# A change to a kernel

A Trainium2 kernel in raw Bass. Each change is traced through the code before it is run; then its result is given, and at the end why.

## The inputs

From the reference program:

~~~python
kernel_name = 'mk_prb_d1_jaxref_r8_9b9305'
~~~

The reference program's inputs, by name, type and shape:

~~~text
L0_attn_X: float32 [2, 1024, 256]
L0_attn_W_in: float32 [768, 256]
L0_attn_b_in: float32 [768]
L0_attn_W_out: float32 [256, 256]
L0_attn_b_out: float32 [256]
L0_ffn_gate_w: float32 [64, 256]
L0_ffn_gate_up_proj: float32 [64, 256, 192]
L0_ffn_down_proj: float32 [64, 96, 256]
L0_ffn_shared_gate_w: float32 [192, 256]
L0_ffn_shared_up_w: float32 [192, 256]
L0_ffn_shared_down_w: float32 [256, 192]
~~~

## The kernel

This version passes the check below. Parts that the changes do not touch are left out, as marked.

~~~python
from contextlib import ExitStack
import concourse.bass as bass
from concourse import mybir
F32 = mybir.dt.float32
F32R = mybir.dt.float32r
U32 = mybir.dt.uint32
I32 = mybir.dt.int32
ALU = mybir.AluOpType
ACT = mybir.ActivationFunctionType
AX_X = mybir.AxisListType.X
P = 128
D = 256
KD = D // P
T = 2048
NT = T // P
NG = 4
TG = NT // NG
GT = TG * P
SEQ_TILES = NT // 2
ROT = D // 2
E = 64
TOPK = 6
CAP = 64
I = 96
SI = 2 * I
NP = E // 2
NW = 3
ROW = D + E
# ... lines 29 to 31 left out
GATE0 = SH0 + 2 * SI
WCOLS = GATE0 + E
EPS = 1e-5
# ... lines 35 to 45 stand in the diff
B_H = 1
B_EO = 2
B_HT = 3
B_QK = (4, 5)
B_V = 6
B_A = 7
B_SH = (4, 5, 6)
B_SHD = 7
# ... lines 54 to 69 stand in the diff
          cos_t, sin_t, out, rows, sums):
# ... lines 71 to 83 stand in the diff
        def sb(name, shape, dt=F32):
            return ctx.enter_context(nc.sbuf_tensor(name, shape, dt))
        def sem(name):
            return ctx.enter_context(nc.semaphore(name))
        x = sb("x", [P, NT, D])
        scores = sb("scores", [P, NT, E])
# ... lines 90 to 102 left out
        ident = sb("ident", [P, P])
        ones = sb("ones", [P, P], F32R)
        bias_hl = sb("bias_hl", [P, QKV + D], F32R)
        cos = sb("cos", [P, SEQ_TILES, ROT])
        sin = sb("sin", [P, SEQ_TILES, ROT])
        stats = sb("stats", [P, NT, 6])
        mv = sb("mv", [P, NT, 2])
        var = sb("var", [P, NT])
        rstd = sb("rstd", [P, NT])
        minus_half = sb("minus_half", [P, TG])
        kconst_i = sb("kconst_i", [P, NT], I32)
        kconst = sb("kconst", [P, NT])
# ... lines 115 to 117 left out
        best = sb("best", [P, NT, 8])
        best_sh = sb("best_sh", [P, TG, 8])
# ... lines 120 to 124 left out
        cand = sb("cand", [P, CAP])
        other = sb("other", [E, CAP])
        slots = sb("slots", [E, 2, CAP])
# ... lines 128 to 136 left out
        rot_q = sb("rot_q", [P, 2, ROT])
        rot_k = sb("rot_k", [P, 2, ROT])
# ... lines 139 to 154 left out
        hid = sb("hid", [P, I])
# ... lines 156 to 162 left out
        key = woA[:, :, :, :].rearrange("p s k d -> p (s k d)").rearrange("p (j h e) -> p j h e", h=2, e=E)
        keyT = eo[:, :, :].rearrange("p r d -> p (r d)")
        ps = ctx.enter_context(nc.psum_tensor("ps", [P, 8, 512], F32))
        x_in = [sem(f"x_in{g}") for g in range(NG)]
# ... lines 167 to 175 left out
        vconst_ok = sem("vconst_ok")
# ... lines 177 to 181 left out
        resid_ok = sem("resid_ok")
        chunk_ok = sem("chunk_ok")
        hi_ok = sem("hi_ok")
        lo_ok = sem("lo_ok")
# ... lines 186 to 191 left out
        scores_ok = sem("scores_ok")
        xn_out = [sem(f"xn_out{g}") for g in range(NG)]
        scores_out = sem("scores_out")
# ... lines 195 to 197 left out
        qkv_copied = sem("qkv_copied")
        v_copied = sem("v_copied")
        qrot_ok = sem("qrot_ok")
        kv_ok = sem("kv_ok")
# ... lines 202 to 212 left out
        shd_ok = sem("shd_ok")
        shadd_ok = sem("shadd_ok")
# ... lines 215 to 219 left out
        gu_in = [sem(f"gu_in{r}") for r in range(NW)]
        dn_in = [sem(f"dn_in{r}") for r in range(NW)]
# ... lines 222 to 233 left out
        sum_in = [sem(f"sum_in{g}") for g in range(NT // PART)]
# ... lines 235 to 238 left out
        def tiles(g):
            return range(TG * g, TG * g + TG)
        def logits(t):
            j = t % TG
            return ps[:, B_LOGITS[t // TG % 2], E * j:E * j + E]
        def w_cols(n):
            return slice(2 * P * n, min(2 * P * n + 2 * P, GATE0))
        def rotate(eng, done, a, tmp, c, s):
            pairs = a[:, 0:ROT].rearrange("p (h two) -> p h two", two=2)
            done(eng.tensor_tensor(tmp[:, 0, :], a[:, 0:ROT], c, ALU.mult))
# ... lines 249 to 262 stand in the diff
            for g in range(NG):
                sp.dma_start(x[:, TG * g:TG * g + TG, :], x_d[:, TG * g:TG * g + TG, :]).then_inc(x_in[g], 16)
            sp.dma_start(w_raw[:, 0:6, :], W_in.rearrange("(n p) d -> p n d", p=P)).then_inc(win_in, 16)
            for b, n in ((b_in, 0), (b_out, QKV)):
                for r in (0, 32):
                    sp.dma_start(bias[r:r + 1, n:n + b.shape[0]], b.rearrange("(a n) -> a n", a=1)).then_inc(bias_in, 16)
            def weights(i):
                if i >= NW:
                    sp.wait_ge(up_ok, i - NW + 1)
                sp.dma_start(gu[:, i % NW, :, :, :],
                             gate_up[2 * i:2 * i + 2].rearrange("e (p k) n -> p e k n", k=KD)).then_inc(gu_in[i % NW], 16)
                if i >= NW:
                    sp.wait_ge(down_ok, i - NW + 1)
                sp.dma_start(dn[:, i % NW, :, :], down[2 * i:2 * i + 2].rearrange("e i d -> i e d")).then_inc(dn_in[i % NW], 16)
            sums_p = sums.rearrange("(p n) d -> p n d", p=P)
            share = 2 * SUMROWS // P // 3
            for g in range(NG):
                sp.wait_ge(xn_ok, TG * g + TG)
                sp.dma_start(rows_d[:, TG * g:TG * g + TG, 0:D], xn[:, TG * g:TG * g + TG, :]).then_inc(xn_out[g], 16)
                if g == 0:
                    sp.dma_start(cos[:, :, :], cos_t.rearrange("(n p) d -> p n d", p=P)).then_inc(table_in, 16)
                    sp.dma_start(sin[:, :, :], sin_t.rearrange("(n p) d -> p n d", p=P)).then_inc(table_in, 16)
                elif g == 1:
                    sp.dma_start(w_raw[:, 8, :], sh_gate[0:P, :]).then_inc(sh_in, 16)
                    sp.dma_start(w_raw[0:SI - P, 9, :], sh_gate[P:SI, :]).then_inc(sh_in, 16)
                    sp.dma_start(w_raw[SI - P:P, 9, :], sh_up[P:SI, :]).then_inc(sh_in, 16)
                    sp.dma_start(w_raw[:, 10, :], sh_up[0:P, :]).then_inc(sh_in, 16)
# ... lines 290 to 303 stand in the diff
            sums_d = sums.rearrange("(s r) d -> s r d", s=2)
            for n in range(NT // PART):
                part = slice(PART * P * n, PART * P * n + PART * P)
                sp.dma_start(q[:, PART * n:PART * n + PART, :],
                             sums_d[0, part, :].rearrange("(n p) d -> p n d", p=P)).then_inc(sum_in[n], 16)
                if n >= 4:
                    sp.wait_ge(total_ok, n - 3)
                sp.dma_start(w_raw[:, PART * (n % 4):PART * (n % 4) + PART, :],
                             sums_d[1, part, :].rearrange("(n p) d -> p n d", p=P)).then_inc(sum_in[n], 16)
            sp.wait_ge(out_done, 16 * NT // PART)
        @block.gpsimd
        def _(pool):
            steps = [0]
            def done(ins):
                steps[0] += 1
                ins.then_inc(gstep, 1)
                pool.wait_ge(gstep, steps[0])
            done(pool.memset(ident[:, :], 0.0))
            pool.affine_select(out=ident[:, :], in_=ident[:, :], compare_op=ALU.not_equal, fill=1.0, base=0,
                               pattern=[[-1, P]], channel_multiplier=1).then_inc(ident_ok, 1)
            pool.wait_ge(ident_ok, 1)
            done(pool.memset(minus_half[:, :], -0.5))
            done(pool.memset(base[0:P // 2, :], float(T)))
            done(pool.memset(base[P // 2:P, :], float(T + SUMROWS)))
            done(pool.iota(kconst_i[:, :], pattern=[[-P, NT]], base=T, channel_multiplier=-1))
            done(pool.iota(cpart_i[0:P // 2, :], pattern=[[0, 1]], base=0, channel_multiplier=1))
            pool.iota(cpart_i[P // 2:P, :], pattern=[[0, 1]], base=0, channel_multiplier=1).then_inc(iota_ok, 1)
            pool.wait_ge(iota_ok, 1)
            def rstds(g):
                pool.wait_ge(var_ok, g + 1)
                s = slice(TG * g, TG * g + TG)
                pool.tensor_tensor(rstd[:, s], var[:, s], minus_half[:, :], ALU.pow).then_inc(rstd_ok, 1)
            def residual(g):
                pool.wait_ge(xn_ok, TG * g + TG)
                s = slice(TG * g, TG * g + TG)
                pool.tensor_tensor(x[:, s, :], x[:, s, :], xn[:, s, :], ALU.add).then_inc(resid_ok, 1)
            def group_scores(g):
                pool.wait_ge(exp_ok, TG * g + TG)
                pool.wait_ge(einv_ok, g + 1)
                s = slice(TG * g, TG * g + TG)
                pool.tensor_tensor(scores[:, s, :], expo[:, g % 2, :, :],
                                   einv[:, s].unsqueeze(2).to_broadcast([P, TG, E]), ALU.mult).then_inc(scores_ok, 1)
            def weight_low(n, c):
                pool.wait_ge(hi_ok, number[c] + 1)
# ... lines 348 to 353 left out
                else:
                    st = stage.rearrange("p (k m) -> p k m", k=2)
                    done(pool.tensor_tensor(sdT_lo[:, 0, :], st[:, 0, :], sdT_hi[:, 0, :].bitcast(F32), ALU.subtract))
                    pool.tensor_tensor(sdT_lo[0:SI - P, 1, :], st[0:SI - P, 1, :],
                                       sdT_hi[0:SI - P, 1, :].bitcast(F32), ALU.subtract).then_inc(wlo_ok, 1)
            def inverse_norm(t):
                pool.wait_ge(qkv_copied, t + 1)
                done(pool.tensor_scalar(ssm[:, t:t + 1], ss[:, t:t + 1], 1e-24, None, ALU.max))
                pool.tensor_tensor(rnorm[:, t:t + 1], ssm[:, t:t + 1], minus_half[:, 0:1], ALU.pow).then_inc(rnorm_ok, 1)
            n_low = 0
            for g in range(NG):
                rstds(g)
# ... lines 366 to 372 stand in the diff
                    n_low += 1
                elif c[0] == "qkv":
# ... lines 375 to 382 stand in the diff
                    pool.wait_ge(wsl_ok, 2 * (i - 3))
                pool.indirect_dma_start(gx[:, i % 4, :], None, rows[:, :],
                                        bass.IndirectOffsetOnAxis(ap=from_row[:, i:i + 1], axis=0),
                                        bounds_check=T - 1, oob_is_err=False).then_inc(gx_in[i % 4], 16)
            pool.wait_ge(index_ok, 1)
            for g in range(NG):
                pool.wait_ge(xn_out[g], 16)
# ... lines 390 to 408 stand in the diff
            def qkv_copy(t):
                act.wait_ge(qkv_ok, t + 1)
                bank = ps[:, B_QK[t % 2], :]
                act.wait_ge(xn_out[t // TG], 16)
                act.wait_ge(resid_ok, t // TG + 1)
                act.activation(q[:, t, :], bank[:, 0:D], ACT.Copy)
                if t >= 3:
                    act.wait_ge(kv_ok, t - 2)
                act.activation(k[:, t % 3, :], bank[:, D:2 * D], ACT.Copy)
                act.activation(v[:, t % 3, :], ps[:, B_V, 0:D], ACT.Copy).then_inc(v_copied, 1)
                if t:
                    act.wait_ge(qkv_copied, t)
                act.activation(ksq[:, :], bank[:, D:2 * D], ACT.Square,
                               accum_out=ss[:, t:t + 1]).then_inc(qkv_copied, 1)
            n_low = 0
# ... lines 424 to 430 stand in the diff
                                   ACT.Copy).then_inc(hi_ok, 1)
                elif c[0] == "x":
                    g, kd = c[1] // 2, c[1] % 2
                    act.activation(xT_hi[:, kd, GT * g:GT * g + GT], bank, ACT.Copy).then_inc(hi_ok, 1)
                elif c[0] == "w":
# ... lines 436 to 439 left out
                    act.activation(w_stage[:, n_low % 2, 0:KD * m], bank[:, 0:KD * m], ACT.Copy)
                    act.activation(wT_hi[:, :, cols], bank[:, 0:KD * m].rearrange("p (k m) -> p k m", k=KD),
                                   ACT.Copy).then_inc(hi_ok, 1)
                    n_low += 1
                elif c[0] == "sd":
                    act.wait_ge(wlo_ok, n_low - 1)
                    b2 = bank.rearrange("p (k m) -> p k m", k=2)
# ... lines 447 to 450 left out
                    act.activation(sdT_hi[0:SI - P, 1, :], b2[0:SI - P, 1, :], ACT.Copy).then_inc(hi_ok, 1)
                    n_low += 1
                elif c[0] == "wo":
# ... lines 454 to 460 stand in the diff
                    for j in range(TG):
                        t = TG * g + j
# ... lines 463 to 469 stand in the diff
                if i >= 2:
                    act.wait_ge(up_ok, i - 1)
                act.activation(gxT[:, i % 2, :, :], ps[:, B_GXT, 0:D].rearrange("p (k c) -> p k c", k=KD),
                               ACT.Copy).then_inc(gxT_ok, 1)
            def silu(i):
# ... lines 475 to 477 left out
                act.activation(sg[:, :], ps[:, B_H, 0:I], ACT.Silu).then_inc(sg_ok, 1)
# ... lines 479 to 481 left out
            for i in range(NP):
                if i + 2 < NP:
# ... lines 484 to 487 left out
                act.activation(hidT[:, :], ps[0:I, B_HT, 0:P], ACT.Copy).then_inc(hidT_ok, 1)
                if i + 1 < NP:
                    silu(i + 1)
# ... lines 491 to 497 stand in the diff
                            act.wait_ge(shid_ok, 2 * g)
                        act.activation(sh_sg[:, 0, :], ps[:, B_SH[0], :], ACT.Silu).then_inc(silu_ok, 1)
                        act.activation(sh_sg[0:SI - P, 1, :], ps[0:SI - P, B_SH[1], :], ACT.Silu).then_inc(silu_ok, 1)
                        act.wait_ge(shid_ok, 2 * g + 1)
                        if g:
                            act.wait_ge(shd_ok, 2 * g)
# ... lines 504 to 506 left out
                    elif f[0] == "qt":
# ... lines 508 to 511 left out
                        act.activation(qT_hi[:, t % 2, :, :], ps[:, B_QT[t % 2], 0:D].rearrange("p (k c) -> p k c", k=KD),
                                       ACT.Copy).then_inc(qhi_ok, 1)
            for n in range(NT // PART):
                act.wait_ge(total_ok, n + 1)
                act.dma_start(out_d[:, PART * n:PART * n + PART, :], x[:, PART * n:PART * n + PART, :]).then_inc(out_done, 16)
            act.wait_ge(out_done, 16 * NT // PART)
# ... lines 518 to 520 left out
        def _(pe):
            def a_sum(t):
                pe.wait_ge(kv_ok, t + 1)
                pe.wait_ge(rnorm_ok, t + 1)
                for h in range(KD):
                    mm = pe.matmul(ps[:, B_A, 2 * (t // SEQ_TILES) + h:2 * (t // SEQ_TILES) + h + 1],
                                   kv[:, t % 3, P * h:P * h + P], rnorm[:, t:t + 1],
                                   start=(t == 0 and h == 0), stop=(t == NT - 1), skip_group_check=True)
                mm.then_inc(a_ok, 1)
            def project(t):
                if t == 0:
# ... lines 532 to 538 stand in the diff
                        pe.wait_ge(v_copied, t)
                    mms = [(ones[:, :], bias_hl[:, cols])]
                    mms += [(a[:, kd, P * t:P * t + P], b[:, kd, cols])
                            for kd in range(KD) for a, b in passes(xT_hi, xT_lo, wT_hi, wT_lo)]
                    for m, (a, b) in enumerate(mms):
                        mm = pe.matmul(o, a, b, start=(m == 0), stop=(m == len(mms) - 1))
                mm.then_inc(qkv_ok, 1)
# ... lines 546 to 559 stand in the diff
                    tr.then_inc(chunk_ok, 1)
                elif c[0] == "x":
                    g, kd = c[1] // 2, c[1] % 2
                    for j, t in enumerate(tiles(g)):
                        pe.wait_ge(xn_ok, t + 1)
                        tr = pe.transpose(bank[:, P * j:P * j + P], xn[:, t, P * kd:P * kd + P], ident[:, :])
                    tr.then_inc(chunk_ok, 1)
                elif c[0] == "w":
                    pe.wait_ge(*((win_in, 16) if c[1] < 3 else (sh_in, 64)))
                    blocks = (w_cols(c[1]).stop - w_cols(c[1]).start) // P
                    for b in range(blocks):
                        for kd in range(KD):
                            src = 2 * c[1] + b if c[1] < 3 else 2 * c[1] + b + 2
                            at = P * (blocks * kd + b)
                            tr = pe.transpose(bank[:, at:at + P], w_raw[:, src, P * kd:P * kd + P], ident[:, :])
                    tr.then_inc(chunk_ok, 1)
                elif c[0] == "sd":
                    pe.wait_ge(sd_in, 16)
                    for b in range(2):
                        pe.transpose(bank[:, P * b:P * b + P], sd_raw[:, b, 0:P], ident[:, :])
                        tr = pe.transpose(bank[0:SI - P, D + P * b:D + P * b + P], sd_raw[:, b, P:SI], ident[:, :])
                    tr.then_inc(chunk_ok, 1)
                elif c[0] == "wo":
                    pe.wait_ge(wout_in, 16)
                    for kd in range(KD):
                        for b in range(2):
                            at = P * (2 * kd + b)
                            tr = pe.transpose(bank[:, at:at + P], w_raw[:, 6 + b, P * kd:P * kd + P], ident[:, :])
                    tr.then_inc(chunk_ok, 1)
                elif c[0] == "key":
                    pe.wait_ge(marked_ok, NG)
                    for j in range(4):
                        tr = pe.transpose(bank[:, P * j:P * j + P],
                                          key[:, 4 * c[1] + j, :, :].rearrange("p h e -> p (h e)"), ident[:, :])
                    tr.then_inc(chunk_ok, 1)
                elif c[0] == "logits":
                    g = c[1]
                    n = number[("x", 2 * g + 1)]
                    pe.wait_ge(hi_ok, n + 1)
                    pe.wait_ge(lo_ok, lows(n + 1))
                    if g >= 2:
                        pe.wait_ge(shifted_ok, TG * (g - 1))
                    for t in tiles(g):
                        o = logits(t)
                        mms = [(a[:, kd, P * t:P * t + P], b[:, kd, GATE0:WCOLS])
                               for kd in range(KD) for a, b in passes(xT_hi, xT_lo, wT_hi, wT_lo)]
# ... lines 606 to 612 stand in the diff
                         ident[0:E, 0:E]).then_inc(slotsT_ok, 1)
            def gx_transposes(i):
                pe.wait_ge(gx_in[i % 4], 16 * (i // 4 + 1))
                if i:
                    pe.wait_ge(gxT_ok, i)
                for kd in range(KD):
                    tr = pe.transpose(ps[:, B_GXT, 0:D][:, P * kd:P * kd + P], gx[:, i % 4, kd:D:KD], ident[:, :])
                tr.then_inc(gtr_ok, 1)
            def shared_up(g, b):
                if g and b == 0:
                    pe.wait_ge(shid_ok, 2 * g)
                cols = slice(SH0 + P * b, SH0 + P * b + P)
                mms = [(w[:, kd, cols], xx[:, kd, GT * g:GT * g + GT])
                       for kd in range(KD) for w, xx in passes(wT_hi, wT_lo, xT_hi, xT_lo)]
                for m, (a, r) in enumerate(mms):
                    mm = pe.matmul(ps[:, B_SH[b], :], a, r, start=(m == 0), stop=(m == len(mms) - 1))
                mm.then_inc(shup_ok, 1)
            def shared_down(t2):
                g = t2 // 2
                pe.wait_ge(shhi_ok, 2 * g + 2)
                pe.wait_ge(shlo_ok, 2 * g + 2)
                if t2:
                    pe.wait_ge(shadd_ok, t2)
                else:
                    pe.wait_ge(woa_ok, 2)
                for half in range(2):
                    j = 2 * (t2 % 2) + half
                    mms = [(a[0:n, kt, P * j:P * j + P], b[0:n, kt, :])
                           for kt, n in ((0, P), (1, SI - P)) for a, b in passes(sh_hi, sh_lo, sdT_hi, sdT_lo)]
                    for m, (a, b) in enumerate(mms):
                        mm = pe.matmul(ps[:, B_SHD, D * half:D * half + D], a, b, start=(m == 0), stop=(m == len(mms) - 1))
                mm.then_inc(shd_ok, 1)
            def q_transposes(t):
                pe.wait_ge(qrot_ok, t + 1)
                pe.wait_ge(shid_ok, 2 * NG)
                if t >= 2:
                    pe.wait_ge(qhi_ok, t - 1)
                    pe.wait_ge(qlo_ok, t - 1)
                for kd in range(KD):
                    tr = pe.transpose(ps[:, B_QT[t % 2], 0:D][:, P * kd:P * kd + P], q[:, t, P * kd:P * kd + P], ident[:, :])
                tr.then_inc(qt_ok, 1)
            def dense(t):
                pe.wait_ge(qlo_ok, t + 1)
                if t == 0:
                    pe.wait_ge(shadd_ok, NT // 2)
                if t >= 2:
                    pe.wait_ge(dadd_ok, t - 1)
                s = t // SEQ_TILES
                mms = [(ones[:, :], bias_hl[:, QKV:QKV + D])]
                mms += [(a[:, t % 2, kd, :], b[:, s, kd, :])
                        for kd in range(KD) for a, b in passes(qT_hi, qT_lo, woA_hi, woA_lo)]
                for m, (a, b) in enumerate(mms):
                    mm = pe.matmul(ps[:, B_OUT[t % 2], 0:D], a, b, start=(m == 0), stop=(m == len(mms) - 1))
                mm.then_inc(dense_ok, 1)
            pe.wait_ge(hi_ok, len(chunks))
            pe.wait_ge(index_ok, 1)
            def up(i):
                pe.wait_ge(gxT_ok, i + 1)
                pe.wait_ge(gu_in[i % NW], 16 * (i // NW + 1))
                if i:
                    pe.wait_ge(hid_ok, i)
                for kd in range(KD):
                    for e in range(2):
                        mm = pe.matmul(ps[CAP * e:CAP * e + CAP, B_H, 0:2 * I], gxT[:, i % 2, kd, CAP * e:CAP * e + CAP],
                                       gu[:, i % NW, e, kd, :], start=(kd == 0), stop=(kd == KD - 1))
                mm.then_inc(up_ok, 1)
            gx_transposes(0)
            up(0)
            gx_transposes(1)
            for i in range(NP):
                if i + 2 < NP:
# ... lines 684 to 687 left out
                pe.transpose(ps[0:I, B_HT, 0:P], hid[:, :], ident[:, :]).then_inc(ht_ok, 1)
                if i + 1 < NP:
                    up(i + 1)
                for f in FILL[i]:
                    if f[0] == "qkv":
                        project(f[1])
                    elif f[0] == "scale":
                        pe.wait_ge(qkv_copied, NT)
                        for t in range(NT - LAG, NT):
                            a_sum(t)
                    elif f[0] == "up":
                        shared_up(f[1], f[2])
                    elif f[0] == "down":
                        shared_down(f[1])
                    elif f[0] == "qt":
# ... lines 703 to 705 left out
                if i == NP - 1:
                    dense(NT - 1)
                pe.wait_ge(hidT_ok, i + 1)
                pe.wait_ge(dn_in[i % NW], 16 * (i // NW + 1))
                if i:
                    pe.wait_ge(eo_ok, i)
                for e in range(2):
                    mm = pe.matmul(ps[CAP * e:CAP * e + CAP, B_EO, 0:D], hidT[:, CAP * e:CAP * e + CAP],
                                   dn[:, i % NW, e, :], start=True, stop=True)
                mm.then_inc(down_ok, 1)
        @block.vector
        def _(dve):
            steps = [0]
            def step(ins):
                steps[0] += 1
                ins.then_inc(vstep, 1)
                return steps[0]
            def done(ins):
                dve.wait_ge(vstep, step(ins))
            def layer_stats(g):
                dve.wait_ge(x_in[g], 16)
                for t in tiles(g):
                    n = step(dve.bn_stats(stats[:, t, :], x[:, t, :]))
                dve.wait_ge(vstep, n)
                for t in tiles(g):
                    n = step(dve.bn_aggr(mv[:, t, :], stats[:, t, :]))
                dve.wait_ge(vstep, n)
                dve.tensor_scalar(var[:, TG * g:TG * g + TG], mv[:, TG * g:TG * g + TG, 1], EPS, None,
                                  ALU.add).then_inc(var_ok, 1)
            def normalise(g):
                dve.wait_ge(rstd_ok, g + 1)
                for t in tiles(g):
                    dve.tensor_scalar(xn[:, t, :], x[:, t, :], mv[:, t, 0:1], rstd[:, t:t + 1],
# ... lines 739 to 745 stand in the diff
                                      wT_hi[:, :, GATE0:WCOLS].bitcast(F32), ALU.subtract).then_inc(lo_ok, 1)
                else:
                    g, kd = c[1] // 2, c[1] % 2
                    s = slice(GT * g, GT * g + GT)
                    dve.tensor_tensor(xT_lo[:, kd, s], bank, xT_hi[:, kd, s].bitcast(F32), ALU.subtract).then_inc(lo_ok, 1)
            def choose(g):
                dve.wait_ge(logits_ok, g + 1)
                for t in tiles(g):
                    n = step(dve.max(best[:, t, :], logits(t)))
                dve.wait_ge(vstep, n)
                if g >= 2:
                    dve.wait_ge(exp_ok, TG * (g - 1))
                for j, t in enumerate(tiles(g)):
                    dve.tensor_scalar(shifted[:, g % 2, j, 0:E], logits(t), best[:, t, 0:1], LOWEST,
                                      ALU.subtract, ALU.max).then_inc(shifted_ok, 1)
                s = slice(TG * g, TG * g + TG)
                done(dve.tensor_tensor(best_sh[:, :, 0:TOPK], best[:, s, 0:TOPK],
                                       best[:, s, 0:1].to_broadcast([P, TG, TOPK]), ALU.subtract))
                done(dve.tensor_scalar(best_sh[:, :, 0:TOPK], best_sh[:, :, 0:TOPK], LOWEST, None, ALU.max))
                dve.wait_ge(shifted_ok, TG * g + TG)
                for j in range(TG):
                    n = step(dve.match_replace(marked[:, j, :], best_sh[:, j, :], shifted[:, g % 2, j, :], CHOSEN))
                dve.wait_ge(vstep, n)
                j0 = TG * g % SEQ_TILES
                dve.scalar_tensor_tensor(out=key[:, j0:j0 + TG, g // 2, :], in0=marked[:, :, 0:E], scalar=CHOSEN,
                                         in1=kconst[:, s].unsqueeze(2).to_broadcast([P, TG, E]),
                                         op0=ALU.is_equal, op1=ALU.mult).then_inc(marked_ok, 1)
                dve.wait_ge(marked_ok, g + 1)
                dve.wait_ge(exp_ok, TG * g + TG)
                dve.reciprocal(einv[:, s], esum[:, s]).then_inc(einv_ok, 1)
            dve.memset(zeros[:, :], 0.0).then_inc(vconst_ok, 1)
            n = step(dve.memset(shifted[:, :, :, E:E + 2], PADDED))
            n = step(dve.memset(best_sh[:, :, TOPK:8], PADDED))
            n = step(dve.memset(bias_hl[:, :].bitcast(F32), 0.0))
            n = step(dve.memset(ones[:, :].bitcast(F32), 1.0))
            dve.wait_ge(iota_ok, 1)
            n = step(dve.tensor_copy(kconst[:, :], kconst_i[:, :]))
            n = step(dve.tensor_copy(cpart[:, :], cpart_i[:, :]))
            dve.wait_ge(vstep, n)
# ... lines 785 to 806 stand in the diff
            done(dve.tensor_copy(bias_top[32:33, :].bitcast(F32R), bias[32:33, :]))
            dve.tensor_tensor(bias_hl[32:33, :], bias[32:33, :], bias_top[32:33, :],
                              ALU.subtract).then_inc(bias_ok, 1)
            choose(3)
            dve.wait_ge(hi_ok, number[("key", 1)] + 1)
            for r in range(CAP // 8):
# ... lines 813 to 823 stand in the diff
            slotsT = ps[:, B_SLOTS, 0:E].rearrange("c (i two) -> c i two", two=2)
            n = step(dve.tensor_copy(keyc[0:CAP, :], slotsT[0:CAP, :, 0]))
            done(dve.tensor_copy(keyc[CAP:P, :], slotsT[CAP:P, :, 1]))
            n = step(dve.tensor_scalar(tokf[:, :], keyc[:, :], -1.0, float(T), ALU.mult, ALU.add))
            done(dve.tensor_scalar(padc[:, :], keyc[:, :], 0.0, cpart[:, :], ALU.is_equal, ALU.mult))
            n = step(dve.tensor_scalar(from_row[:, :], tokf[:, :], float(T - 1), None, ALU.min))
            done(dve.scalar_tensor_tensor(out=to_row[:, :], in0=padc[:, :], scalar=base[:, :], in1=keyc[:, :],
                                          op0=ALU.add, op1=ALU.subtract))
            dve.sem_inc(index_ok, 1)
            def scale_wout():
                dve.wait_ge(a_ok, NT)
                dve.wait_ge(hi_ok, number[("wo", 0)] + 1)
                done(dve.tensor_copy(acol[:, :], ps[:, B_A, 0:4]))
                for s in range(2):
                    for kd in range(KD):
                        a = acol[:, 2 * s + kd:2 * s + kd + 1]
                        n = step(dve.tensor_scalar(woA[:, s, kd, :], woT[:, kd, :], a, None, ALU.mult))
                    dve.wait_ge(vstep, n)
                    done(dve.tensor_copy(woA_hi[:, s, :, :], woA[:, s, :, :]))
# ... lines 843 to 851 stand in the diff
                    dve.wait_ge(hid_ok, i - 3)
                for e in range(2):
                    s = slice(CAP * e, CAP * e + CAP)
                    dve.tensor_copy(wsl[s, i % 4:i % 4 + 1], gx[s, i % 4, D + 2 * i + e:D + 2 * i + e + 1]).then_inc(wsl_ok, 1)
            def hidden(i):
# ... lines 857 to 860 left out
                dve.scalar_tensor_tensor(out=hid[:, :], in0=sg[:, :], scalar=wsl[:, i % 4:i % 4 + 1],
                                         in1=ps[:, B_H, I:2 * I], op0=ALU.mult, op1=ALU.mult).then_inc(hid_ok, 1)
            def add_dense(t):
                dve.wait_ge(dense_ok, t + 1)
                dve.wait_ge(shadd_ok, NT // 2)
                dve.tensor_tensor(x[:, t, :], ps[:, B_OUT[t % 2], 0:D], x[:, t, :], ALU.add).then_inc(dadd_ok, 1)
# ... lines 867 to 869 left out
            for i in range(NP):
                if i + 2 < NP:
# ... lines 872 to 883 stand in the diff
                            dve.wait_ge(shhi_ok, 2 * g)
                            dve.wait_ge(shlo_ok, 2 * g)
                        dve.tensor_tensor(sh_hid[:, 0, :], sh_sg[:, 0, :], ps[:, B_SH[2], :], ALU.mult).then_inc(shid_ok, 1)
                        dve.wait_ge(silu_ok, 2 * g + 2)
                        dve.tensor_tensor(sh_hid[0:SI - P, 1, :], sh_sg[0:SI - P, 1, :], ps[SI - P:P, B_SH[1], :],
                                          ALU.mult).then_inc(shid_ok, 1)
                        dve.wait_ge(shhi_ok, 2 * g + 1)
                        if g:
                            dve.wait_ge(shd_ok, 2 * g)
                        dve.tensor_tensor(sh_lo[:, 0, :], sh_hid[:, 0, :], sh_hi[:, 0, :].bitcast(F32),
                                          ALU.subtract).then_inc(shlo_ok, 1)
# ... lines 895 to 917 stand in the diff
                    dve.wait_ge(scattered, 16 * (i - 3))
                dve.tensor_copy(eo[:, i % 4, :], ps[:, B_EO, 0:D]).then_inc(eo_ok, 1)
            dve.wait_ge(dadd_ok, NT)
            for n in range(NT // PART):
                s = slice(PART * n, PART * n + PART)
                dve.wait_ge(sum_in[n], 32)
                dve.tensor_tensor(x[:, s, :], x[:, s, :], q[:, s, :], ALU.add).then_inc(half_sum, 1)
                dve.wait_ge(half_sum, n + 1)
                dve.tensor_tensor(x[:, s, :], x[:, s, :], w_raw[:, PART * (n % 4):PART * (n % 4) + PART, :],
                                  ALU.add).then_inc(total_ok, 1)
# ... lines 928 to 931 left out
def rope_tables(seq, rot):
# ... lines 933 to 936 left out
    return _np.cos(angle).astype(_np.float32), (_np.sin(angle) * sign).astype(_np.float32)
def kernel(**inputs):
# ... lines 939 to 945 left out
    named += list(zip(("cos_table", "sin_table"), rope_tables(1024, 128)))
# ... lines 947 to 949 left out
    for i, (shape, dtype) in enumerate(_OUTS):
        dt = _mybir.dt.from_np(_np.dtype(dtype))
        args.append(nc.dram_tensor(f"out_{i}_dram", shape, dt, kind="ExternalOutput").ap())
    rows = nc.dram_tensor("token_rows", (T, ROW), _mybir.dt.float32, kind="Internal").ap()
# ... lines 954 to 957 left out
~~~

## The check

Each version is built for the chip and then run in the instruction-level simulator with its race detector on. The run must end, and the outputs must be finite and agree with the reference within bounds. A version can fail by a data race, a semaphore race, a deadlock, NaN or inf, wrong values, a read of memory that it has not written, or a refusal by the build. The simulator fills memory that was never written with NaN and refuses most reads of bytes that still belong to an earlier tile.

## Change 1, to the kernel above

~~~diff
--- before.py
+++ after.py
@@ -35,11 +35,12 @@
 LOWEST = -87.3
 PADDED = 1.0
 CHOSEN = 2.0
-POOL_T = 8
 EARLY_T = 9
+WARM_UP = 12
 LAG = 3
 PART = 2
 B_CHUNK = (0, 1)
+B_CHUNK4 = (0, 1, 4, 5)
 B_LOGITS = (2, 3)
 B_SLOTS = 3
 B_GXT = 0
@@ -54,16 +55,21 @@
 B_QT = (4, 5)
 B_OUT = (6, 7)
 FILL = [[] for _ in range(NP)]
-for _t in range(EARLY_T, NT):
-    FILL[_t - EARLY_T] += [("qkv", _t)]
+for _t in range(NT):
+    FILL[_t] += [("rotq", _t)]
+    if _t >= EARLY_T:
+        FILL[_t - EARLY_T] += [("qkv", _t)]
 _at = NT - EARLY_T
-FILL[_at] += [("scale", 0)]
-for _g, _slots in enumerate(((0, 0, 1), (2, 2, 4), (6, 6, 8), (10, 10, 12))):
-    for _b, _i in enumerate(_slots):
-        FILL[_at + _i] += [("up", _g, _b)]
-for _t2, _i in reversed(list(enumerate((3, 4, 7, 8, 11, 12, 13, 13)))):
-    FILL[_at + _i] = [("down", _t2)] + FILL[_at + _i]
-_at += 14
+FILL[_at + 1] += [("scale", 0)]
+for _g in range(NG):
+    _s = _at + 4 * _g - (_g > 0)
+    for _b, _i in enumerate((0, 0, 1) if _g == 0 else (0, 1, 2)):
+        FILL[_s + _i] += [("up", _g, _b)]
+    _s = _at + 4 * _g + 2
+    FILL[_s] += [("hid", _g)]
+    FILL[_s + 1] += [("down", 2 * _g)]
+    FILL[_s + 2] += [("down", 2 * _g + 1)]
+_at += 4 * NG
 for _t in range(NT):
     FILL[_at + _t * (NP - _at) // NT] += [("qt", _t)]
 def build(nc, X, W_in, b_in, W_out, b_out, gate_w, gate_up, down, sh_gate, sh_up, sh_down,
@@ -71,13 +77,17 @@
     x_d = X.rearrange("b s d -> (b s) d").rearrange("(n p) d -> p n d", p=P)
     out_d = out.rearrange("b s d -> (b s) d").rearrange("(n p) d -> p n d", p=P)
     rows_d = rows.rearrange("(n p) c -> p n c", p=P)
-    order = [("gate", 0), ("x", 0), ("x", 1), ("x", 2), ("x", 3), ("w", 0)]
-    order += [("logits", 0), ("w", 1), ("x", 4), ("x", 5), ("logits", 1), ("w", 2), ("x", 6), ("x", 7)]
-    order += [("logits", 2), ("logits", 3), ("qkv", 0), ("key", 0), ("key", 1), ("qkv", 1), ("qkv", 2), ("qkv", 3)]
-    order += [("w", 3), ("w", 4), ("qkv", 4), ("qkv", 5), ("sd", 0), ("wo", 0)]
-    order += [("qkv", t) for t in range(6, EARLY_T)]
+    order = [("gate", 0), ("x", 0), ("x", 1), ("x", 2), ("x", 3), ("logits", 0), ("x", 4), ("x", 5), ("exp", 0)]
+    order += [("logits", 1), ("x", 6), ("x", 7), ("exp", 1), ("w", 0), ("logits", 2), ("w", 1), ("exp", 2)]
+    order += [("logits", 3), ("w", 2), ("w", 3), ("exp", 3), ("w", 4), ("key", 0), ("key", 1), ("qkv", 0)]
+    order += [("qkv", 1), ("sd", 0), ("wo", 0)]
+    order += [("qkv", t) for t in range(2, EARLY_T)]
     chunks = [c for c in order if c[0] in ("gate", "x", "w", "key", "sd", "wo")]
     number = {c: n for n, c in enumerate(chunks)}
+    before_qkv = [c for c in order[:order.index(("qkv", 0))] if c in number]
+    bank_of = {c: B_CHUNK4[n % 4] if c in before_qkv else B_CHUNK[n % 2] for n, c in enumerate(chunks)}
+    freed = {c: max([m + 1 for m, d in enumerate(chunks[:n]) if bank_of[d] == bank_of[c]], default=0)
+             for n, c in enumerate(chunks)}
     def lows(n):
         return sum(c[0] in ("gate", "x") for c in chunks[:n])
     with ExitStack() as ctx:
@@ -249,14 +259,14 @@
             done(eng.tensor_tensor(tmp[:, 1, :].rearrange("p (h two) -> p h two", two=2), pairs[:, :, ::-1],
                                    s.rearrange("p (h two) -> p h two", two=2), ALU.mult))
             return eng.tensor_tensor(a[:, 0:ROT], tmp[:, 0, :], tmp[:, 1, :], ALU.add)
-        def rotate_tile(eng, done, t):
-            c, s = cos[:, t % SEQ_TILES, :], sin[:, t % SEQ_TILES, :]
+        def tables(t):
+            return cos[:, t % SEQ_TILES, :], sin[:, t % SEQ_TILES, :]
+        def rotate_k(eng, done, t):
             eng.wait_ge(qkv_copied, t + 1)
-            done(rotate(eng, done, k[:, t % 3, :], rot_k, c, s))
+            done(rotate(eng, done, k[:, t % 3, :], rot_k, *tables(t)))
             if t >= 3:
                 eng.wait_ge(a_ok, t - 2)
             eng.tensor_tensor(kv[:, t % 3, :], k[:, t % 3, :], v[:, t % 3, :], ALU.mult).then_inc(kv_ok, 1)
-            rotate(eng, done, q[:, t, :], rot_q, c, s).then_inc(qrot_ok, 1)
         @block.sync
         def _(sp):
             sp.dma_start(w_raw[0:E, 11, :], gate_w).then_inc(gate_in, 16)
@@ -290,14 +300,17 @@
                 elif g == 2:
                     sp.dma_start(sd_raw[:, :, :], sh_down.rearrange("(n p) i -> p n i", p=P)).then_inc(sd_in, 16)
                     sp.dma_start(w_raw[:, 6:8, :], W_out.rearrange("(n p) d -> p n d", p=P)).then_inc(wout_in, 16)
+            for n in range(NG):
+                sp.wait_ge(scores_ok, n + 1)
+                sp.dma_start(rows_d[:, TG * n:TG * n + TG, D:ROW], scores[:, TG * n:TG * n + TG, :]).then_inc(scores_out, 16)
+            weights(0)
+            weights(1)
+            weights(2)
+            sp.wait_ge(vconst_ok, 1)
             for n in range(3):
                 sp.dma_start(sums_p[:, share * n:share * n + share, :],
                              zeros[:, None, :].to_broadcast([P, share, D])).then_inc(zero_out, 16)
-                sp.wait_ge(scores_ok, n + 1)
-                sp.dma_start(rows_d[:, TG * n:TG * n + TG, D:ROW], scores[:, TG * n:TG * n + TG, :]).then_inc(scores_out, 16)
-            sp.wait_ge(scores_ok, NG)
-            sp.dma_start(rows_d[:, NT - TG:NT, D:ROW], scores[:, NT - TG:NT, :]).then_inc(scores_out, 16)
-            for i in range(NP):
+            for i in range(NW, NP):
                 weights(i)
             sp.wait_ge(scattered, 16 * NP)
             sp.wait_ge(qt_ok, NT)
@@ -366,7 +379,7 @@
             for c in order:
                 if c[0] == "x" and c[1] % 2:
                     residual(c[1] // 2)
-                elif c[0] == "logits":
+                elif c[0] == "exp":
                     group_scores(c[1])
                 elif c[0] in ("w", "sd"):
                     weight_low(n_low, c)
@@ -375,8 +388,7 @@
                     if c[1] == 0:
                         pool.wait_ge(table_in, 32)
                     inverse_norm(c[1])
-                    if c[1] < POOL_T:
-                        rotate_tile(pool, done, c[1])
+                    rotate_k(pool, done, c[1])
             def gather(i):
                 if i >= 4:
                     pool.wait_ge(gtr_ok, i - 3)
@@ -390,19 +402,21 @@
             pool.wait_ge(scores_out, 16 * NG)
             for i in range(4):
                 gather(i)
+            gather(4)
+            gather(5)
             pool.wait_ge(zero_out, 48)
             for i in range(NP):
+                if i + 6 < NP:
+                    gather(i + 6)
+                for f in FILL[i - 1] if i else []:
+                    if f[0] == "qkv":
+                        inverse_norm(f[1])
                 pool.wait_ge(eo_ok, i + 1)
                 if i:
                     pool.wait_ge(scattered, 16 * i)
                 pool.indirect_dma_start(sums[:, :], bass.IndirectOffsetOnAxis(ap=to_row[:, i:i + 1], axis=0),
                                         eo[:, i % 4, :], None, bounds_check=2 * SUMROWS - 1, oob_is_err=True,
                                         compute_op=ALU.add).then_inc(scattered, 16)
-                if i + 4 < NP:
-                    gather(i + 4)
-                for f in FILL[i]:
-                    if f[0] == "qkv":
-                        inverse_norm(f[1])
             pool.wait_ge(scattered, 16 * NP)
         @block.scalar
         def _(act):
@@ -424,7 +438,7 @@
             for c in order:
                 if c[0] in ("gate", "x", "w", "key", "sd", "wo"):
                     n = number[c]
-                    bank = ps[:, B_CHUNK[n % 2], :]
+                    bank = ps[:, bank_of[c], :]
                     act.wait_ge(chunk_ok, n + 1)
                 if c[0] == "gate":
                     act.activation(wT_hi[:, :, GATE0:WCOLS], bank[:, 0:KD * E].rearrange("p (k e) -> p k e", k=KD),
@@ -454,7 +468,7 @@
                     act.activation(woT[:, :, :], bank.rearrange("p (k m) -> p k m", k=KD), ACT.Copy).then_inc(hi_ok, 1)
                 elif c[0] == "key":
                     act.activation(keyT[:, 4 * P * c[1]:4 * P * c[1] + 4 * P], bank, ACT.Copy).then_inc(hi_ok, 1)
-                elif c[0] == "logits":
+                elif c[0] == "exp":
                     g = c[1]
                     if g >= 2:
                         act.wait_ge(scores_ok, g - 1)
@@ -463,7 +477,7 @@
                         act.wait_ge(shifted_ok, t + 1)
                         act.activation(expo[:, g % 2, j, :], shifted[:, g % 2, j, 0:E], ACT.Exp,
                                        accum_out=esum[:, t:t + 1]).then_inc(exp_ok, 1)
-                else:
+                elif c[0] == "qkv":
                     qkv_copy(c[1])
             def gxT_copy(i):
                 act.wait_ge(gtr_ok, i + 1)
@@ -491,7 +505,7 @@
                 for f in FILL[i]:
                     if f[0] == "qkv":
                         qkv_copy(f[1])
-                    elif f[0] == "up" and f[2] == 2:
+                    elif f[0] == "hid":
                         g = f[1]
                         act.wait_ge(shup_ok, 3 * g + 3)
                         if g:
@@ -532,7 +546,11 @@
                     pe.wait_ge(wlo_ok, 3)
                     pe.wait_ge(hi_ok, number[("w", 2)] + 1)
                     pe.wait_ge(bias_ok, 1)
-                if t >= 2:
+                if t < 2:
+                    n = max(number[c] for c in before_qkv if bank_of[c] == B_QK[t])
+                    pe.wait_ge(hi_ok, n + 1)
+                    pe.wait_ge(lo_ok, lows(n + 1))
+                else:
                     pe.wait_ge(qkv_copied, t - 1)
                 for o, cols in ((ps[:, B_QK[t % 2], :], slice(0, 2 * D)), (ps[:, B_V, 0:D], slice(2 * D, 3 * D))):
                     if t and cols.start:
@@ -546,14 +564,16 @@
                 if t >= LAG:
                     a_sum(t - LAG)
             pe.wait_ge(ident_ok, 1)
+            for _ in range(WARM_UP):
+                pe.transpose(ps[:, B_A, 0:P], ident[:, :], ident[:, :])
             pe.wait_ge(gate_in, 16)
             for c in order:
                 if c[0] in ("gate", "x", "w", "key", "sd", "wo"):
                     n = number[c]
-                    bank = ps[:, B_CHUNK[n % 2], :]
-                    if n >= 2:
-                        pe.wait_ge(hi_ok, n - 1)
-                        pe.wait_ge(lo_ok, lows(n - 1))
+                    bank = ps[:, bank_of[c], :]
+                    if freed[c]:
+                        pe.wait_ge(hi_ok, freed[c])
+                        pe.wait_ge(lo_ok, lows(freed[c]))
                 if c[0] == "gate":
                     for kd in range(KD):
                         tr = pe.transpose(bank[:, E * kd:E * kd + E], w_raw[0:E, 11, P * kd:P * kd + P], ident[0:E, 0:E])
@@ -606,7 +626,7 @@
                         for m, (a, b) in enumerate(mms):
                             mm = pe.matmul(o, a, b, start=(m == 0), stop=(m == len(mms) - 1))
                     mm.then_inc(logits_ok, 1)
-                else:
+                elif c[0] == "qkv":
                     project(c[1])
             pe.wait_ge(slots_ok, 1)
             pe.transpose(ps[:, B_SLOTS, 0:E], slots[:, :, :].rearrange("e two c -> e (two c)"),
@@ -739,7 +759,7 @@
                                       ALU.subtract, ALU.mult).then_inc(xn_ok, 1)
             def low_part(c):
                 n = number[c]
-                bank = ps[:, B_CHUNK[n % 2], :]
+                bank = ps[:, bank_of[c], :]
                 dve.wait_ge(hi_ok, n + 1)
                 if c[0] == "gate":
                     dve.tensor_tensor(wT_lo[:, :, GATE0:WCOLS], bank[:, 0:KD * E].rearrange("p (k e) -> p k e", k=KD),
@@ -785,22 +805,22 @@
             layer_stats(0)
             layer_stats(1)
             normalise(0)
+            low_part(("gate", 0))
             normalise(1)
-            low_part(("gate", 0))
             layer_stats(2)
             low_part(("x", 0))
             low_part(("x", 1))
             layer_stats(3)
+            normalise(2)
             low_part(("x", 2))
             low_part(("x", 3))
-            normalise(2)
-            choose(0)
             normalise(3)
             low_part(("x", 4))
             low_part(("x", 5))
-            choose(1)
+            choose(0)
             low_part(("x", 6))
             low_part(("x", 7))
+            choose(1)
             choose(2)
             dve.wait_ge(bias_in, 64)
             n = step(dve.tensor_copy(bias_hl[0:1, :], bias[0:1, :]))
@@ -813,11 +833,9 @@
                 done(dve.max(cand[:, 8 * r:8 * r + 8], keyT[:, :]))
                 if r + 1 < CAP // 8:
                     done(dve.match_replace(keyT[:, :], cand[:, 8 * r:8 * r + 8], keyT[:, :], -1.0))
-            done(dve.tensor_copy(other[:, :], cand[E:2 * E, :]))
-            done(dve.scalar_tensor_tensor(out=other[:, :], in0=cand[0:E, ::-1], scalar=0.0, in1=other[:, :],
-                                          op0=ALU.is_equal, op1=ALU.mult))
+            done(dve.tensor_copy(other[:, :], cand[E:2 * E, ::-1]))
             for copy in range(2):
-                n = step(dve.tensor_tensor(slots[:, copy, :], cand[0:E, :], other[:, ::-1], ALU.add))
+                n = step(dve.tensor_tensor(slots[:, copy, :], cand[0:E, :], other[:, :], ALU.max))
             dve.wait_ge(vstep, n)
             dve.sem_inc(slots_ok, 1)
             dve.wait_ge(slotsT_ok, 1)
@@ -843,9 +861,7 @@
                     dve.tensor_tensor(woA_lo[:, s, :, :], woA[:, s, :, :], woA_hi[:, s, :, :].bitcast(F32),
                                       ALU.subtract).then_inc(woa_ok, 1)
             dve.wait_ge(table_in, 32)
-            dve.wait_ge(qrot_ok, POOL_T)
-            for t in range(POOL_T, EARLY_T):
-                rotate_tile(dve, done, t)
+            dve.wait_ge(kv_ok, EARLY_T)
             def take_scores(i):
                 dve.wait_ge(gx_in[i % 4], 16 * (i // 4 + 1))
                 if i >= 4:
@@ -872,12 +888,24 @@
                     take_scores(i + 2)
                 if i + 1 < NP:
                     hidden(i + 1)
-                for f in FILL[i]:
+                for f in FILL[i - 1] if i else []:
                     if f[0] == "qkv":
-                        rotate_tile(dve, done, f[1])
+                        rotate_k(dve, done, f[1])
                     elif f[0] == "scale":
                         scale_wout()
-                    elif f[0] == "up" and f[2] == 2:
+                    elif f[0] == "down":
+                        t2 = f[1]
+                        xx = x[:, 2 * t2:2 * t2 + 2, :]
+                        dve.wait_ge(shd_ok, t2 + 1)
+                        dve.wait_ge(resid_ok, NG)
+                        dve.tensor_tensor(xx, ps[:, B_SHD, :].rearrange("p (n d) -> p n d", n=2), xx,
+                                          ALU.add).then_inc(shadd_ok, 1)
+                for f in FILL[i]:
+                    if f[0] == "rotq":
+                        t = f[1]
+                        dve.wait_ge(qkv_copied, t + 1)
+                        rotate(dve, done, q[:, t, :], rot_q, *tables(t)).then_inc(qrot_ok, 1)
+                    elif f[0] == "hid":
                         g = f[1]
                         dve.wait_ge(silu_ok, 2 * g + 1)
                         if g:
@@ -895,23 +923,17 @@
                         dve.wait_ge(shhi_ok, 2 * g + 2)
                         dve.tensor_tensor(sh_lo[0:SI - P, 1, :], sh_hid[0:SI - P, 1, :],
                                           sh_hi[0:SI - P, 1, :].bitcast(F32), ALU.subtract).then_inc(shlo_ok, 1)
-                    elif f[0] == "down":
-                        t2 = f[1]
-                        xx = x[:, 2 * t2:2 * t2 + 2, :]
-                        dve.wait_ge(shd_ok, t2 + 1)
-                        dve.wait_ge(resid_ok, NG)
-                        dve.tensor_tensor(xx, ps[:, B_SHD, :].rearrange("p (n d) -> p n d", n=2), xx,
-                                          ALU.add).then_inc(shadd_ok, 1)
                     elif f[0] == "qt":
-                        if f[1]:
-                            add_dense(f[1] - 1)
                         t = f[1]
                         dve.wait_ge(qhi_ok, t + 1)
                         if t >= 2:
                             dve.wait_ge(dense_ok, t - 1)
                         dve.tensor_tensor(qT_lo[:, t % 2, :, :], ps[:, B_QT[t % 2], 0:D].rearrange("p (k c) -> p k c", k=KD),
                                           qT_hi[:, t % 2, :, :].bitcast(F32), ALU.subtract).then_inc(qlo_ok, 1)
+                        if t >= 2:
+                            add_dense(t - 2)
                 if i == NP - 1:
+                    add_dense(NT - 2)
                     add_dense(NT - 1)
                 dve.wait_ge(down_ok, i + 1)
                 if i >= 4:
~~~

### Trace

1. The diff, hunk by hunk.
- Constants: POOL_T goes, WARM_UP = 12 and B_CHUNK4 = (0,1,4,5) arrive.
- FILL: a "rotq" in each of trips 0 to 15, "hid" entries, "up"/"down"/"scale" moved, `_at += 4 * NG`.
- order: "exp" split from "logits"; `bank_of` and `freed` dictionaries.
- rotate_tile becomes rotate_k; q is rotated elsewhere.
- SP: scores DMAs first, weights(0..2), then the zeros DMAs after vconst_ok.
- Pool: exp, rotate_k for t < 9, gathers six ahead, inverse_norm from `FILL[i - 1]`.
- ACT: bank_of, exp, "hid".
- PE: waits in project(0/1), warm-up into B_A, `freed` waits.
- DVE: order of low_part/choose; `other` by copy and max; kv_ok wait; `FILL[i - 1]` for k rotation, scale and shadd; `FILL[i]` for rotq, hid, qt; add_dense(t-2).

2. Chunk banks. Numbers: gate 0, x0..x7 = 1..8, w0..w4 = 9..13, key 14, 15, sd 16, wo 17. Banks by n%4: gate 0, x0 1, x1 4, x2 5, x3 0, and on to w3 0, w4 1, key0 4, key1 5. sd and wo take n%2, banks 0 and 1. freed: x3 → 1, x4 → 2, w3 → 9, key0 → 11, sd → 13, wo → 14. Does anything read a bank after its hi_ok and lo_ok? Gate and x banks are read by low_part, covered by `lows(freed[c])`; w and sd lows read a stage in SBUF. project(0) waits hi_ok 15 and project(1) waits 16, which cover key0 and key1 in banks 4 and 5. The banks are handed over in order.

3. Warm-up. Twelve transposes write bank 7 and read ident after `pe.wait_ge(ident_ok, 1)`. The first a_sum has start=True at t == 0, h == 0, and matmuls complete in program order by the Trainium skill's TensorE page, so the stale bits are cleared. Nobody reads bank 7 before scale_wout.

4. Front phase for a cycle. DVE: low x4, x5, choose(0), low x6, x7, choose(1), choose(2). choose(0) ends on exp_ok 4. ACT reaches exp 0 after x5; x5 needs only PE, whose logits 0 precedes x4. PE x6 waits freed 4, already met. exp 2 waits scores_ok 1; Pool's group_scores(0) needs einv_ok 1, from choose(0). logits 3 waits shifted_ok 8, from choose(1). No cycle appears here.

5. Slots. `other` is now the reversed second half, and the sum gated by is_equal becomes a max. Keys are zero or positive (kconst is T minus a token index), and one list is sorted down while the other is reversed. The results agree wherever the two lists do not overlap in 64 slots. The operands are fp32 in SBUF with start partitions 64 and 0.

6. kv hand-over. Pool does rotate_k for 0..8; DVE waits `kv_ok, EARLY_T` = 9 before its own. rotate_k(9) runs in DVE trip 1. Its consumer a_sum(9) is in project(12), PE trip 3. inverse_norm(9) is in Pool trip 1. rotate_k(12), DVE trip 4, waits a_ok 10, made in PE trip 3. These all move forward.

7. Gathers. Before the loop gather(5) waits gtr_ok 2 and wsl_ok 4; PE has already issued gx_transposes(0) and (1). In trip i, gather(i+6) waits gtr_ok i+3, from gx_transposes(i+2) in PE's trip i. Lines 684 to 687 and 867 to 869 are left out, but the counts fit the visible `if i + 2 < NP`.

8. rot_q. rotq(7) in DVE trip 7 ends in an add whose inc is qrot_ok, with no own-engine wait. Trip 8 has neither qkv nor scale in FILL[7], so the next write of rot_q[:, 0, :] follows without a vstep wait. It is a write after a read on one in-order engine. The kernel elsewhere guards such cases, as `dve.wait_ge(hid_ok, i - 3)` does before wsl. The Trainium skill says VectorE is strict FIFO and warns of read after write, but does not say that this direction is unsafe. This stays a possible race, not a certain one.

9. FILL positions of the shared work. `_at` = 16 - 9 = 7. For g = 0: up 7, 7, 8; hid 9; down 10, 11. For g = 1: `_s` = 10, up 10, 11, 12; hid 13; down 14, 15. For g = 3: up 18, 19, 20; hid 21; ("down", 6) in FILL[22], ("down", 7) in FILL[23]. Then `_at += 16` gives 23, and qt goes to 23 + 9t//16: qt 0 and qt 1 both in FILL[23], qt 2 in FILL[24], qt 15 in FILL[31]. So FILL[23] = down 7, qt 0, qt 1.

10. Middle trip for downs. PE trip 11 runs shared_down(1), waiting shadd_ok 1. DVE trip 11 handles `FILL[i - 1]` = FILL[10], down 0, before its down_ok 12 wait. That advances. Likewise shared_down(7) in PE trip 23 waits shadd_ok 7, produced by down 6 from FILL[22] in DVE trip 23.

11. Who needs shadd_ok 8, and when? dense(0) has `if t == 0: pe.wait_ge(shadd_ok, NT // 2)`, value 8. Lines 703 to 705, the body of PE's qt branch, are left out. The printed `if i == NP - 1: dense(NT - 1)` leaves only dense(15) after the fills, so the qt entries must issue dense(0..14) as they come. The removed DVE pairing `if f[1]: add_dense(f[1] - 1)` points to qt t issuing dense(t-1). Hence dense(0) is issued in PE trip 23, at qt 1.

12. Who makes the eighth increment? The only shadd_ok increment is DVE's "down" branch, now under `for f in FILL[i - 1] if i else []`. Down 7 sits in FILL[23], so it runs in DVE trip 24. To get there DVE must leave trip 23, which ends with `dve.wait_ge(down_ok, i + 1)`, value 24. PE's 24th down_ok comes from its down matmuls of trip 23, placed after its fills, behind dense(0). PE waits for shadd_ok 8; DVE waits for down_ok 24. Neither can move. DVE's qt 0 and qt 1 work in trip 23 needs only qhi_ok and finishes, so qlo_ok gives no escape.

13. Could the earlier layout hide this? There the downs ended at FILL[20] and were added by DVE in the same trip, with qt from 21. Both margins have been removed.

14. Weighing. The cycle at trip 23 holds on every schedule, resting on one inferred placement of dense(0). The rot_q reuse comes earlier but is only a possible report. The forecast is that PE and DVE block each other at trip 23 and the run never ends.

Verdict before the run: it deadlocks (chance of passing: 6 in 100).

### Result

The version failed with a data race.

~~~text
PsumBankConflict: PSUM bank conflict (core 0): PE WRITE(ps) and the earlier Activation READ(ps) both use PSUM bank 5, partitions 0-31, and nothing orders them: the earlier instruction is Activation instruction #130 and engine PE is only synchronized with Activation instructions through #126.
Prior Instruction I-1050 : ACT Activation wait:S[qkv_copied]>=15 out=[dt.float32@ksq_set:[[256, 128], [1, 256]], dt.float32@ss_set+15:[[16, 128], [1, 1]]] in=[dt.float32@ps_set+2816:[[4096, 128], [1, 256]], 0, 1, 0] func=ActivationFunctionType.Square  update:S[qkv_copied]++1
Current Instruction I-2103 :  PE Matmult out=[dt.float32@ps_set+2560:[[4096, 128], [1, 512]]] in=[dt.float32r@xT_hi_set:[[4096, 128], [1, 512]], dt.float32r@wT_hi_set+896:[[2432, 128], [1, 128]]] start_tensor_calc=True stop_tensor_calc=False tile_size=(128, 128) tile_position=(0, 0) 
~~~

## Trying a fix

PE writes all 512 columns of bank 5 (2560 = 5 * 512) from wT_hi column 896 = 768 + 128: shared_up(0, 1). The ACT Square reads 2816 into ss+15: qkv_copy(15). Moving "scale" to `_at + 1` put its `pe.wait_ge(qkv_copied, NT)` in trip 8, behind up (0, 0) and (0, 1) in trip 7; project(15) waited only for 14. The repair must supply count 16 before the first shared write. A wait in shared_up keeps the new layout. Two further missing orders are mended: by step 12, dense(0), likely issued at qt 1, waits in trip 23 for shadd_ok 8 from DVE trip 24, so qt starts one trip later; by step 8, rot_q is rewritten in trip 8 without a wait for its last reader.

~~~diff
--- before.py
+++ after.py
@@ -70,5 +70,5 @@
     FILL[_s + 1] += [("down", 2 * _g)]
     FILL[_s + 2] += [("down", 2 * _g + 1)]
-_at += 4 * NG
+_at += 4 * NG + 1
 for _t in range(NT):
     FILL[_at + _t * (NP - _at) // NT] += [("qt", _t)]
@@ -640,4 +640,6 @@
                 tr.then_inc(gtr_ok, 1)
             def shared_up(g, b):
+                if g == 0 and b == 0:
+                    pe.wait_ge(qkv_copied, NT)
                 if g and b == 0:
                     pe.wait_ge(shid_ok, 2 * g)
@@ -905,4 +907,6 @@
                         t = f[1]
                         dve.wait_ge(qkv_copied, t + 1)
+                        if t:
+                            dve.wait_ge(qrot_ok, t)
                         rotate(dve, done, q[:, t, :], rot_q, *tables(t)).then_inc(qrot_ok, 1)
                     elif f[0] == "hid":
~~~

ACT makes qkv_copied 16 in trip 6, needing kv_ok 13 from DVE trip 4, so the PE wait in trip 7 can end. With `_at` 24, two qt entries fall in each of trips 24 to 31, and DVE adds down 7 early in trip 24. The qrot_ok wait counts DVE's own earlier increments only. The remaining risk is a left-out line, or a later hazard that the stopped run never reached; a pass is likely. Chance of passing: 80 in 100.

The patched version passed the check.

The pass confirms that `shared_up(0, 1)` is ordered behind `qkv_copy(15)`, and the patch cures that race, though it was not run on a chip. "count 16 before the first shared write" asks too much. The message has PE synchronized through Activation instruction #126, and the four activations of `qkv_copy(15)` are #127 to #130, so `qkv_copy(14)`, the last reader of bank 4, is already covered. No wait stands between `shared_up(0, 0)` and `shared_up(0, 1)`, so a wait at `b == 1` would do. That overlap and one trip of qt lead are given up. "Two further missing orders" is also too strong for the first, which is a possible cycle of waits; the second is a reuse of rot_q with no wait between, which no run showed to be a race. The `_at` hunk rests on a guessed `dense` placement; neither it nor the rot_q wait was tested alone.

## Why change 1 failed

The PSUM page of the Trainium skill decides the case: two engines on one bank × quadrant must be ordered. In the passing kernel "scale" stood first in FILL[7], so its wait protected the ups. By that page an overlap on a chip raises `PSUM_COLLISION` and spoils reads, so a chip can be harmed whenever the timing overlaps.

The trace in hindsight. Step 9 listed "up 7, 7, 8" but never asked what banks 4 and 5 held before the first up, and no step followed the `qkv_copied` wait that moved with "scale". The printed `B_SH = (4, 5, 6)`, `B_QK = (4, 5)`, `FILL[_at + 1] += [("scale", 0)]` and tile 15 in FILL[6] show the gap. Step 2 checked the hand-over from chunks to qkv, not from qkv to the shared expert.

Steps 11 to 12 describe a likely second fault that is met later, at trip 23. No run reached it. Step 14 ranked it first because the earlier race had been missed. The patched version avoids it by starting qt in trip 24, after down 7 has been issued in trip 23, so DVE can add it early in trip 24.

Step 8's rot_q reuse was left as possible. The patched version waits for `qrot_ok` before each reuse. Whether the checker would have reported it was not run.

To carry over. When a scheduled entry that carries a wait is moved later, list every PSUM bank and buffer that the wait guarded. For each access that now comes before the wait, check that it is still ordered, by its own wait or through others, after the completion of the earlier accesses that it conflicts with.
